# A change to a kernel

A Trainium2 kernel in raw Bass. Each change is traced through the code before it is run; then its result is given, and at the end why.

## The inputs

From the reference program:

~~~python
kernel_name = 'mk_decoder_postln_d1_seqx_r4_9ecaa2'
~~~

The reference program's inputs, by name, type and shape:

~~~text
x: float32 [4, 1024, 256]
ctx_1024: float32 [4, 77, 256]
mask_BxS2_if0: int32 [4, 77]
L0_attn_wq: float32 [1024, 256]
L0_attn_bq: float32 [1024]
L0_attn_wk: float32 [1024, 256]
L0_attn_bk: float32 [1024]
L0_attn_wv: float32 [1024, 256]
L0_attn_bv: float32 [1024]
L0_attn_wo: float32 [256, 1024]
L0_attn_bo: float32 [256]
L0_xattn_Wk: float32 [256, 256]
L0_xattn_bk: float32 [256]
L0_xattn_Wv: float32 [256, 256]
L0_xattn_bv: float32 [256]
L0_xattn_Wq: float32 [256, 256]
L0_xattn_bq: float32 [256]
L0_xattn_Woff: float32 [80, 256]
L0_xattn_boff: float32 [80]
L0_xattn_Wo: float32 [256, 256]
L0_xattn_bo: float32 [256]
L0_ffn_clip_x: float32 [1]
L0_ffn_clip_down: float32 [1]
L0_ffn_w_gate: float32 [704, 256]
L0_ffn_w_up: float32 [704, 256]
L0_ffn_w_down: float32 [256, 704]
~~~

## The kernel

This version passes the check below. Parts that the changes do not touch are left out, as marked.

~~~python
import concourse.bass as bass
import numpy as np
from concourse import mybir
from contextlib import ExitStack
F32 = mybir.dt.float32
F32R = mybir.dt.float32r
BF16 = mybir.dt.bfloat16
ALU = mybir.AluOpType
ACT = mybir.ActivationFunctionType
AX = mybir.AxisListType
B, S, E = 4, 1024, 256
H, D = 16, 64
P = 128
HALF = D // 2
GH = P // HALF
NG = H // GH
GROUPS = B * NG
KT = E // P
TT = S // P
BANK = 512
GC = GH * D
CT = GC // P
# ... lines 23 to 33 left out
OUT_UNITS = 2
# ... lines 35 to 38 left out
PBUF = 4
# ... lines 40 to 65 left out
def attention(nc, dram, y, psum):
    ctx = ExitStack()
    with ctx:
        def sb(name, shape, dt=F32):
            return ctx.enter_context(nc.sbuf_tensor(name, shape, dt))
        def sem(name):
            return ctx.enter_context(nc.semaphore(name))
# ... lines 73 to 76 left out
        wo = sb("wo", [P, CT, E])
# ... lines 78 to 81 left out
        ident = sb("ident", [P, P], BF16)
# ... lines 83 to 95 left out
        drow = sb("den_rows", [P, S])
        dcol = sb("dcol", [P, 2, TT])
        rcol = sb("rcol", [P, 2, TT])
# ... lines 99 to 104 stand in the diff
        s_tab = [sem("rotary_first_half_loaded"), sem("rotary_second_half_loaded")]
        s_first = [sem("x_first_half_loaded"), sem("x_second_half_loaded")]
        s_top = sem("first_operands_loaded")
        s_y = sem("y_loaded")
# ... lines 109 to 112 left out
        s_set = sem("constants_set")
# ... lines 114 to 139 left out
        s_rcol = sem("sums_inverted")
        s_rrow = sem("inverses_stored")
        s_rden = sem("inverses_broadcast")
# ... lines 143 to 148 stand in the diff
        def slot(kind, n, u):
            return ring[place[kind, n, u] % SLOTS]
        def wait_slot(pe, kind, n, u):
# ... lines 152 to 165 left out
            elif kind == "out":
                pe.wait_ge(s_res, OUT_UNITS * n + u + 1)
# ... lines 168 to 174 left out
        def _(sp):
            def load_qk_weights(i):
                sp.dma_start(wqk[:, :, :], dram["wqk"][i % NG]).then_inc(s_wqk, 16)
                sp.dma_start(bqk[:, :], dram["bqk"][i % NG]).then_inc(s_wqk, 16)
            def load_v_weights(i):
                sp.dma_start(wv[:, :, :], dram["wv"][i % NG]).then_inc(s_wv, 16)
                sp.dma_start(bv[:, :], dram["bv"][i % NG].partition_broadcast(P)).then_inc(s_wv, 16)
            def load_x(b):
                sp.dma_start(xT[:, :, :], dram["xT"][b]).then_inc(s_x, 16)
            def stack(p, tokens, loaded):
                for hh in range(2):
                    for eo in range(2):
                        dst = ops[p][D * hh + HALF * eo:D * hh + HALF * (eo + 1), :, tokens].bitcast(F32)
                        src = turned[D * p + HALF * hh:D * p + HALF * (hh + 1), eo, :, tokens]
                        sp.dma_start(dst, src).then_inc(loaded, 16)
            def spread_inverses(n):
# ... lines 191 to 195 left out
                for hh, rows in enumerate(HEADS):
                    sp.dma_start(rden[rows, :], rows_dram[n % 2, hh].partition_broadcast(D)).then_inc(s_rden, 16)
            load_qk_weights(0)
            for hf, tokens in enumerate(HALVES):
                sp.dma_start(xT[:, :, tokens], dram["xT"][0][:, :, tokens]).then_inc(s_first[hf], 16)
                sp.dma_start(rot[:, :, tokens], dram["rot"][:, :, tokens]).then_inc(s_tab[hf], 16)
# ... lines 202 to 207 stand in the diff
            stack(0, HALVES[1], s_ops[0])
            sp.wait_ge(s_qk_done, QK_UNITS)
            load_qk_weights(1)
            sp.wait_ge(s_xs, X_PIECES)
            load_x(1)
            sp.dma_start(y[:, :, :], dram["x"].rearrange("b (t p) e -> p (b t) e", p=P)).then_inc(s_y, 16)
            for i in range(GROUPS):
# ... lines 215 to 218 left out
                if i == 0:
# ... lines 220 to 222 left out
                    sp.dma_start(wo[:, :, :], dram["wo"][0]).then_inc(s_wo, 16)
# ... lines 224 to 233 left out
                if i:
                    sp.wait_ge(s_out, OUT_UNITS * i)
                    sp.dma_start(wo[:, :, :], dram["wo"][i % NG]).then_inc(s_wo, 16)
                spread_inverses(n)
                if i + 2 < GROUPS:
# ... lines 239 to 241 left out
                    if (i + 2) % NG == 0 and (i + 2) // NG + 1 < B:
                        sp.wait_ge(s_xs, X_PIECES * ((i + 2) // NG + 1))
# ... lines 244 to 246 left out
        def _(pe):
            def project_qk(i, u):
                if u == 0:
                    if i == 0:
                        pe.wait_ge(s_wqk, 32)
                    else:
                        pe.wait_ge(s_wqks, i)
                        pe.wait_ge(s_xs, X_PIECES * (i // NG + 1))
# ... lines 255 to 346 left out
            def weigh(n, u):
                i, p = divmod(n, 2)
# ... lines 349 to 356 left out
                for hh, rows in enumerate(HEADS):
                    last = nc.tensor.matmul(obank[rows, hf, a - hf * BANK:BANK], vals[i % 2][:, kt, 2 * p + hh, :],
# ... lines 359 to 361 left out
            def sums(n):
# ... lines 363 to 365 left out
                for hf in range(2):
                    for hh, rows in enumerate(HEADS):
                        last = nc.tensor.matmul(dst[rows, hf, :], ones[:, :],
                                                acc[n % 2][:, hh, hf * BANK:(hf + 1) * BANK], start=True, stop=True)
                last.then_inc(s_den, 1)
            for u in range(QK_UNITS):
# ... lines 372 to 378 stand in the diff
            for n in range(PAIRS):
                i, p = divmod(n, 2)
                for m in range(STEPS):
# ... lines 382 to 459 left out
        def _(dve):
            V = nc.vector
            def rotate(i, u):
# ... lines 463 to 465 left out
                src = slot("qk", i, u)
# ... lines 467 to 485 left out
                V.tensor_tensor(tu[:, 0, :], tu[:, 0, :], od, ALU.subtract).then_inc(s_term, 1)
                V.tensor_tensor(tu[:, 1, :], tu[:, 1, :], ev, ALU.add).then_inc(s_rot, 1)
            highs = [0]
            def split(raw, hi, lo, done):
# ... lines 490 to 492 left out
                V.tensor_tensor(lo, raw, hi.bitcast(F32), ALU.subtract).then_inc(done, 1)
# ... lines 494 to 505 left out
            def values(i, u):
# ... lines 507 to 509 left out
                src = slot("v", i, u)
                V.tensor_tensor(vals[i % 2][:, u * (TT // 2):(u + 1) * (TT // 2), :, :].rearrange("p t h d -> p t (h d)"),
                                src.rearrange("p a (t c) -> p (a t) c", c=GC),
                                bv[:, :].unsqueeze(1).broadcast_to([P, TT // 2, GC]), ALU.add).then_inc(s_vals, 1)
            def maximum(n, c):
# ... lines 515 to 517 left out
                src = slot("max", n, c)
                dst = maxb[:, :, qt - TT // 2] if hf else maxa[:, :, qt]
                if c in MASKED:
                    corner = src[:, :, width - P:width]
                    V.tensor_tensor(corner, corner, later[:, :].unsqueeze(1).broadcast_to([P, 2, P]), ALU.add)\
                     .then_inc(s_mmask, 1)
                    dve.wait_ge(s_mmask, len(MASKED) * n + MASKED.index(c) + 1)
                V.reduce_max(dst, src[:, :, 0:width], AX.X).then_inc(s_mread, 1)
            def negate(n):
# ... lines 527 to 530 left out
                V.tensor_scalar(negz[:, :, :, 0], maxa[:, :, :], -1.0, None, ALU.mult).then_inc(s_neg, 1)
# ... lines 532 to 535 left out
            def normalise(n):
                i, p = divmod(n, 2)
                if p == 0:
                    dve.wait_ge(s_out, OUT_UNITS * i)
                dve.wait_ge(s_rden, 32 * (n + 1))
                dve.wait_ge(s_oc, 2 * (n + 1))
# ... lines 542 to 555 stand in the diff
            for u in range(V_UNITS):
# ... lines 557 to 563 stand in the diff
            negate(0)
            for n in range(PAIRS):
                i, p = divmod(n, 2)
                for m in range(STEPS):
# ... lines 568 to 586 left out
                    if p == 1 and m >= 4 and i % NG == 2 and i // NG + 1 < B:
                        for piece in range(2):
                            split_x(i // NG + 1, 2 * (m - 4) + piece)
                    if m == 2 and n:
# ... lines 591 to 596 stand in the diff
                residual(GROUPS - 1, u)
        @block.gpsimd
        def _(pool):
            G = nc.gpsimd
            def mask_probs(n, u):
                pool.wait_ge(s_exp, NU * n + u + 1)
                block = probs[u % PBUF][:, :, 0:P]
                G.affine_select(block, block, [[0, 2], [1, P]], ALU.is_ge, 0.0, base=0, channel_multiplier=-1)\
                 .then_inc(s_tri, 1)
            def add_probs(n, u):
# ... lines 607 to 615 left out
                src = probs[u % PBUF][:, :, 0:width]
                if kt == 0:
                    G.tensor_copy(dst, src).then_inc(s_acc, 1)
# ... lines 619 to 624 stand in the diff
            pool.wait_ge(s_set, 3)
# ... lines 626 to 631 stand in the diff
                        if u in DIAGONAL:
# ... lines 633 to 638 stand in the diff
HK = H * NK
HG = 4
NHG = H // HG
PIECES = 3
# ... lines 643 to 648 stand in the diff
SOFT_AT = 0
GATHER_AT = [(2, 1), (2, 3), (3, 1), (3, 3)]
AHEAD = [[0, 1], [2], [3], [4]]
FIRST_UNITS = [("x1T", 0), ("x1T", 1), ("kv", 0), ("qT", 0), ("qT", 1), ("off", 0), ("q", 0), ("q", 1), ("i0", 0)]
LAST_UNITS = [("cT", 0), ("cT", 1), ("out", 0), ("out", 1)]
EARLIER_AT = {(4, 0): ("cT", 0), (4, 2): ("cT", 1), (5, 0): ("out", 0), (5, 2): ("out", 1)}
LATER_AT = {(6, 0): ("x1T", 0), (6, 2): ("x1T", 1), (7, 1): ("kv", 0), (8, 0): ("qT", 0), (8, 2): ("qT", 1),
            (9, 1): ("off", 0), (10, 0): ("q", 0), (10, 2): ("q", 1), (14, 3): ("i0", 0)}
LOCATE_AT = [(9, 2), (9, 3), (10, 1), (10, 3), (11, 1), (11, 3), (12, 1), (12, 3), (13, 1), (13, 3)]
def unit_at(b, h, u):
    if b and (h, u) in EARLIER_AT:
        kind, i = EARLIER_AT[h, u]
        return kind, b - 1, i
    if b + 1 < XB and (h, u) in LATER_AT:
        kind, i = LATER_AT[h, u]
        return kind, b + 1, i
    return None
def sample_order():
    order = [(kind, 0, i) for kind, i in FIRST_UNITS]
    for b in range(XB):
# ... lines 669 to 674 left out
    return order + [(kind, XB - 1, i) for kind, i in LAST_UNITS]
class Steps:
    def __init__(self, eng, sem, base):
        self.eng, self.sem, self.base, self.n = eng, sem, base, 0
    def done(self, ins):
        ins.then_inc(self.sem, 1)
# ... lines 681 to 683 left out
    def then(self, ins):
        self.done(ins)
        self.settle()
def cross_attention(nc, dram, y, psum):
    ctx = ExitStack()
    with ctx:
        def sb(name, shape, dt=F32):
            return ctx.enter_context(nc.sbuf_tensor(name, shape, dt))
        def sem(name):
            return ctx.enter_context(nc.semaphore(name))
        wq = sb("xwq", [P, KT, E])
        wkv = sb("xwkv", [P, KT, 2 * E])
# ... lines 696 to 705 stand in the diff
        identb = sb("xidentb", [P, P], BF16)
        power = sb("x_power", [P, TT])
        ctxT = sb("xctxT", [P, 2, KT, P])
# ... lines 709 to 712 left out
        qT = sb("qT", [P, KT, S])
        q = [sb(f"xq{n}", [P, TT, E]) for n in range(2)]
# ... lines 715 to 718 left out
        kvt = sb("kvt", [P, 2, E])
        pieces = [[sb(f"piece{n}_{m}", [P, H, 4, HD], BF16) for n in range(PIECES)] for m in range(2)]
        dx = [sb(f"dx{n}", [P, TT, HK]) for n in range(2)]
        off = [sb(f"off{n}", [P, TT, HK]) for n in range(3)]
        i0b = sb("i0b", [P, TT, NHG, RG], BF16)
        i0T = sb("i0T", [P, NHG // 2, S], BF16)
        near = sb("near", [P, 2 * HG * NK, P], BF16)
# ... lines 726 to 729 left out
        soft = [sb(f"soft{n}", [P, HG * TT, NK]) for n in range(2)]
        smax = sb("smax", [P, HG * TT])
        ssum = sb("ssum", [P, HG * TT])
# ... lines 733 to 738 stand in the diff
        s_prep = sem("vector_prepares")
        s_var1 = sem("x1_variances_ready")
        s_dev1 = sem("x1_variances_raised")
        s_std1 = sem("x1_deviations_ready")
# ... lines 743 to 749 stand in the diff
        s_x1Tc = sem("x1T_copied")
        s_len = sem("lengths_ready")
# ... lines 752 to 789 left out
        ROUNDS = XB * NHG
        HEADS_ALL = XB * H
        def slot(kind, b, i):
            return sam[place[kind, b, i] % 2]
        def batch_rows(b, t):
# ... lines 795 to 808 stand in the diff
                load_context(b + 1)
        @block.tensor
        def _(pe):
            def wait_slot(kind, b, i):
# ... lines 813 to 820 left out
                elif kind == "kv":
                    pe.wait_ge(s_kvr, b + 1)
                elif kind == "qT":
# ... lines 824 to 828 left out
                elif kind == "i0":
# ... lines 830 to 834 left out
            def broadcast(n, k):
                m = NK * n + k
                b, h = divmod(n, H)
                hg, j = divmod(h, HG)
# ... lines 839 to 842 left out
                for hf in range(2):
                    last = nc.tensor.matmul(bc[m % 2][:, hf * BANK:(hf + 1) * BANK],
                                            near[:, HG * NK * (hg % 2) + NK * j + k, :],
                                            i0T[:, hg // 2, hf * BANK:(hf + 1) * BANK], start=True, stop=True)
                last.then_inc(s_bc, 1)
            def sample(n, u):
                b, h = divmod(n, H)
# ... lines 850 to 855 left out
                for t in range(2):
                    tok = (2 * u + t) * P
                    for k in range(NK):
                        out = dst[:, t, 0:2 * W].rearrange("p (s k c) -> p s k c", s=2, k=NK)[:, :, k, :]
                        for p in range(PIECES):
                            last = nc.tensor.matmul(out, onehot[:, n % 2, k, tok:tok + P],
                                                    pieces[b % 2][p][:, h, :, :].rearrange("p (s c) d -> p s (c d)", s=2),
# ... lines 863 to 869 stand in the diff
                    last = nc.tensor.transpose(dst[:, t // 4, t % 4 * P:(t % 4 + 1) * P],
                                               y[:, b * TT + t, kt * P:(kt + 1) * P], ident[:, :])
                last.then_inc(s_x1T, 1)
            def project_kv(b):
                pe.wait_ge(s_in, 32 * (b + 1))
                wait_slot("kv", b, 0)
                dst = slot("kv", b, 0)
                for v in range(2):
                    for kt in range(KT):
                        last = nc.tensor.matmul(dst[:, v, :], ctxT[:, v, kt, :], wkv[:, kt, :],
                                                start=kt == 0, stop=kt == KT - 1)
                last.then_inc(s_kv, 1)
            def project_qT(b, et):
                pe.wait_ge(s_x1Tc, KT * (b + 1))
                wait_slot("qT", b, et)
                dst = slot("qT", b, et)
                for hf in range(2):
                    for kt in range(KT):
                        last = nc.tensor.matmul(dst[:, hf, :], wq[:, kt, et * P:(et + 1) * P],
# ... lines 889 to 910 left out
            def transpose_i0(b):
                pe.wait_ge(s_i0b, b + 1)
                wait_slot("i0", b, 0)
# ... lines 914 to 928 left out
            def project_out(b, hf):
# ... lines 930 to 932 left out
                for t in range(TT // 2):
                    tok = (hf * TT // 2 + t) * P
                    for kt in range(KT):
                        last = nc.tensor.matmul(dst[:, t // 2, t % 2 * E:(t % 2 + 1) * E], tT[:, kt, tok:tok + P],
                                                wo[:, kt, :], start=kt == 0, stop=kt == KT - 1)
                last.then_inc(s_wo, 1)
            def unit(kind, b, i):
                if kind == "x1T":
                    transpose_x1(b, i)
                elif kind == "kv":
                    project_kv(b)
                elif kind == "qT":
# ... lines 945 to 949 left out
                elif kind == "i0":
                    transpose_i0(b)
                elif kind == "cT":
# ... lines 953 to 960 stand in the diff
            for n in range(HEADS_ALL):
                b, h = divmod(n, H)
# ... lines 963 to 970 left out
            for kind, i in LAST_UNITS:
                unit(kind, XB - 1, i)
        @block.scalar
        def _(act):
            A = nc.scalar
# ... lines 976 to 983 left out
            def copy_values(n, u):
                r, j = divmod(n, HG)
# ... lines 986 to 993 left out
            def copy_unit(kind, b, i):
# ... lines 995 to 999 left out
                elif kind == "qT":
# ... lines 1001 to 1003 left out
                    A.activation(qT[:, i, :], wide(kind, b, i), ACT.Identity, bias=bq_col[:, i:i + 1]).then_inc(s_qTc, 1)
# ... lines 1005 to 1008 left out
                elif kind == "i0":
# ... lines 1010 to 1012 left out
                    A.activation(i0T[:, :, :], slot(kind, b, 0).bitcast(BF16), ACT.Copy).then_inc(s_i0T, 1)
                elif kind == "cT":
# ... lines 1015 to 1022 stand in the diff
            for n in range(HEADS_ALL):
                b, h = divmod(n, H)
                r, j = divmod(n, HG)
                for u in range(UNITS):
                    use = unit_at(b, h, u)
                    if use and use[0] == "i0" and n + 1 < HEADS_ALL:
# ... lines 1029 to 1041 left out
            for kind, i in LAST_UNITS:
                copy_unit(kind, XB - 1, i)
        @block.vector
        def _(dve):
# ... lines 1046 to 1048 left out
            def over(ap, shape):
                return ap.broadcast_to(shape)
            def statistics(b, tiles):
                for t in tiles:
                    st.done(V.bn_stats(stats[:, t, :], batch_rows(b, t)))
            def aggregate(n, s_var):
                st.settle()
                for t in range(TT):
                    ins = V.bn_aggr(mv[n][:, t, :], stats[:, t, :])
                ins.then_inc(s_var, 1)
            def normalise(b, n, tiles):
                for t in tiles:
# ... lines 1061 to 1071 stand in the diff
                else:
                    st.done(ins)
            def x2_normalise(b, tiles):
                dve.wait_ge(s_std2, b + 1)
                st.done(normalise(b, 1, tiles))
            def residual(b, hf):
                dve.wait_ge(s_x1b, b + 1)
                dve.wait_ge(s_wo, 2 * b + hf + 1)
                rows_b = y[:, b * TT + 4 * hf:b * TT + 4 * hf + 4, :]
                V.tensor_tensor(rows_b, slot("out", b, hf).rearrange("p h (t e) -> p (h t) e", e=E), rows_b, ALU.add)\
                 .then_inc(s_done, 1)
            def x2_statistics(b, tiles):
                dve.wait_ge(s_done, 2 * b + tiles[-1] // 4 + 1)
                statistics(b, tiles)
            def lengths(b):
                dve.wait_ge(s_in, 32 * (b + 1))
                st.then(V.tensor_copy(maskf[:, :], mask[:, :]))
                st.then(V.tensor_reduce(length[:, 0:1], maskf[:, :], AX.X, ALU.add))
                st.then(V.tensor_scalar(length[:, 0:1], length[:, 0:1], -1.0, float(M - 1), ALU.mult, ALU.add))
                V.reciprocal(length[:, 1:2], length[:, 0:1]).then_inc(s_len, 1)
            def scale_kv(b):
                dve.wait_ge(s_kv, b + 1)
                dve.wait_ge(s_pieces, b)
                src = slot("kv", b, 0)
                kvb = bkv.rearrange("p (s e) -> p s e", s=2)
                for v in range(2):
                    ins = V.tensor_tensor(kvt[:, :, :], src[:, v, :].rearrange("p (s e) -> p s e", s=2), kvb, ALU.add)
                    if v:
                        ins.then_inc(s_kvr, 1)
# ... lines 1101 to 1103 left out
                    for s in range(2):
                        ins = V.tensor_scalar(kvd[:, :, 2 * s + v, :], kvt[:, s, :].rearrange("p (h d) -> p h d", d=HD),
                                              valid[:, v:v + 1], 0.5 if s else 0.5 * HD ** -0.5, ALU.mult, ALU.mult)
                        if v and s:
                            ins.then_inc(s_kvd, 1)
# ... lines 1109 to 1112 left out
            def read_off(b):
                dve.wait_ge(s_off, b + 1)
                src = slot("off", b, 0)
                for hf in range(2):
                    ins = V.tensor_tensor(dx[b % 2][:, 4 * hf:4 * hf + 4, :],
                                          src[:, hf, 0:4 * HK].rearrange("p (t n) -> p t n", n=HK),
                                          over(boff.unsqueeze(1), [P, 4, HK]), ALU.add)
                    if hf:
                        ins.then_inc(s_offr, 1)
                    else:
                        st.done(ins)
            def locate(b, part):
# ... lines 1125 to 1159 left out
                else:
                    V.tensor_tensor(i0b[:, :, :, 2 * HG * NK:3 * HG * NK], c.rearrange("p t (g n) -> p t g n", g=NHG),
                                    d.rearrange("p t (g n) -> p t g n", g=NHG), ALU.subtract).then_inc(s_i0b, 1)
            def multiply(n, u):
# ... lines 1164 to 1171 left out
                V.tensor_tensor(prod[u % 2][:, :, :].rearrange("p t (k d) -> p t k d", d=HD),
                                slot("s", n, u)[:, :, 0:W].rearrange("p t (k d) -> p t k d", d=HD),
                                over(qh, [P, 2, 2 * NK, HD]), ALU.mult).then_inc(s_prod, 1)
            def reduce_(n, u):
                r, j = divmod(n, HG)
                dve.wait_ge(s_prod, UNITS * n + u + 1)
                V.tensor_reduce(sc[:, r % 2, j, 2 * u:2 * u + 2, :],
                                prod[u % 2][:, :, :].rearrange("p t (k d) -> p t k d", d=HD),
                                AX.X, ALU.add).then_inc(s_red, 1)
# ... lines 1181 to 1183 left out
            def softmax(r):
# ... lines 1185 to 1191 left out
                for j in range(HG):
                    scg = sc[:, r % 2, j, :, :].rearrange("p t (k c) -> p t k c", c=2)
                    sm.done(V.tensor_tensor(s4[1][:, j, :, :], s4[0][:, j, :, :], scg[:, :, :, 0], ALU.add))
                sm.settle()
                sm.then(V.tensor_reduce(smax[:, :], soft[1][:, :, :], AX.X, ALU.max))
                V.tensor_tensor(soft[0][:, :, :], soft[1][:, :, :],
                                over(smax[:, :].unsqueeze(2), [P, HG * TT, NK]), ALU.subtract).then_inc(s_sub, 1)
            def weights(r):
                dve.wait_ge(s_e, r + 1)
                sm.then(V.tensor_reduce(ssum[:, :], soft[1][:, :, :], AX.X, ALU.add))
                sm.then(V.reciprocal(smax[:, :], ssum[:, :]))
                sm.then(V.tensor_tensor(wgt[:, :, :, 0], soft[1][:, :, :],
                                        over(smax[:, :].unsqueeze(2), [P, HG * TT, NK]), ALU.mult))
                for j in range(HG):
                    rows_ = slice(j * TT, (j + 1) * TT)
                    ins = V.tensor_tensor(wgt[:, rows_, :, 1], wgt[:, rows_, :, 0], dx_of(r, j), ALU.mult)
                ins.then_inc(s_w, 1)
            def gather(r, j):
                b, hg = divmod(r, NHG)
# ... lines 1211 to 1214 left out
                ins = V.tensor_reduce(
                    ctx2[:, :, h * HD:(h + 1) * HD],
                    vs[:, r % 2, j, :, :].rearrange("p t (k c d) -> p t d k c", k=NK, c=2)[:, :, :, :, 0],
                    AX.X, ALU.add)
# ... lines 1219 to 1231 stand in the diff
                        locate(b + 1, LOCATE_AT.index((h, u)))
                if b:
                    if h == 6 and u in (1, 2):
                        x2_statistics(b - 1, range(4 * (u - 1), 4 * u))
                    if (h, u) == (6, 3):
                        aggregate(1, s_var2)
                    if h == 8:
                        x2_normalise(b - 1, range(2 * u, 2 * u + 2))
            def read_unit(kind, b, i):
                if kind == "kv":
                    scale_kv(b)
                elif kind == "off":
                    read_off(b)
                elif kind == "out":
# ... lines 1246 to 1256 stand in the diff
                locate(0, part)
            for n in range(HEADS_ALL):
                b, h = divmod(n, H)
                r, j = divmod(n, HG)
# ... lines 1261 to 1279 left out
            for hf in range(2):
                residual(XB - 1, hf)
                x2_statistics(XB - 1, range(4 * hf, 4 * hf + 4))
            aggregate(1, s_var2)
            x2_normalise(XB - 1, range(TT))
            st.settle()
# ... lines 1286 to 1302 stand in the diff
                G.tensor_scalar(rstd[1][:, :], mv[1][:, :, 1], EPS, None, ALU.add).then_inc(s_dev2, 1)
                pool.wait_ge(s_dev2, b + 1)
                G.tensor_tensor(rstd[1][:, :], rstd[1][:, :], power[:, :], ALU.pow).then_inc(s_std2, 1)
            def split_kv(b):
# ... lines 1307 to 1310 left out
                G.tensor_tensor(both[:, :, :, 1, :], both[:, :, :, 1, :], both[:, :, :, 0, :], ALU.subtract)\
# ... lines 1312 to 1314 left out
                for p in range(PIECES):
                    piece = pieces[b % 2][p][:, :, :, :].rearrange("p h c d -> p (h c d)")
                    ins = G.tensor_copy(piece, left)
                    if p == PIECES - 1:
                        ins.then_inc(s_pieces, 1)
                    else:
                        ins.then_inc(s_diff, 1)
                        pool.wait_ge(s_diff, (2 * PIECES - 1) * b + 2 * p + 2)
                        G.tensor_tensor(left, left, piece, ALU.subtract).then_inc(s_diff, 1)
                        pool.wait_ge(s_diff, (2 * PIECES - 1) * b + 2 * p + 3)
            def weigh_values(r):
                pool.wait_ge(s_w, r + 1)
                pool.wait_ge(s_vc, UNITS * HG * (r + 1))
                for j in range(HG):
                    v = vs[:, r % 2, j, :, :].rearrange("p t (k d) -> p (t k) d", d=HD)
                    w = wgt[:, j * TT:(j + 1) * TT, :, :].rearrange("p t k c -> p (t k c)").unsqueeze(2)
                    G.tensor_tensor(v, v, w.broadcast_to([P, TT * NK * 2, HD]), ALU.mult).then_inc(s_wm, 1)
                    pool.wait_ge(s_wm, HG * r + j + 1)
                    pair = vs[:, r % 2, j, :, :].rearrange("p t (k c d) -> p (t k) c d", k=NK, c=2)
# ... lines 1334 to 1348 stand in the diff
                if b:
                    x2_deviations(b - 1)
                if b + 1 < XB:
# ... lines 1352 to 1359 stand in the diff
INNER = 704
IT = (INNER + P - 1) // P
IN_ROWS = [min(P, INNER - P * it) for it in range(IT)]
QMAX = 127.0
# ... lines 1364 to 1371 left out
def feed_forward(nc, dram, out, y, psum):
    ctx = ExitStack()
    with ctx:
        def sb(name, shape, dt=F32):
            return ctx.enter_context(nc.sbuf_tensor(name, shape, dt))
        def sem(name):
            return ctx.enter_context(nc.semaphore(name))
        ident = sb("f_ident", [P, P])
        identb = sb("f_identb", [P, P], BF16)
# ... lines 1381 to 1386 left out
        wq = [sb("q_gate", [P, IT, E], BF16), sb("q_up", [P, IT, E], BF16), sb("q_down", [P, KT, INNER], BF16)]
# ... lines 1388 to 1442 left out
        s_res = sem("results_ready")
# ... lines 1444 to 1448 left out
        def _(sp):
            full = (IT - 1) * P
            for n, name in enumerate(("w_gate", "w_up")):
                sp.dma_start(raw[n][:, 0:IT - 1, :], dram[name][0:full].rearrange("(t p) e -> p t e", p=P))\
                  .then_inc(s_load, 16)
                sp.dma_start(raw[n][0:INNER - full, IT - 1, :], dram[name][full:INNER]).then_inc(s_load, 16)
            sp.dma_start(raw[2][:, :, :], dram["w_down"].rearrange("(t p) i -> p t i", p=P)).then_inc(s_load, 16)
            sp.dma_start(ident[:, :], dram["identf"]).then_inc(s_load, 16)
            sp.dma_start(identb[:, :], dram["ident"]).then_inc(s_load, 16)
            sp.dma_start(clips[:, :], dram["clips"].partition_broadcast(P)).then_inc(s_load, 16)
# ... lines 1459 to 1462 left out
            with sp.Fori(0, OUT_PAIRS // 2) as n:
                for par in range(2):
                    m = 2 * n + par
                    sp.wait_ge(s_res, FREE + m + 1)
# ... lines 1467 to 1471 left out
        def _(pe):
            T = nc.tensor
            pe.wait_ge(s_load, 16 * 8)
            def everywhere(n):
                pe.wait_ge(s_top, n + 1)
                T.transpose(psum[0:1, 7, 0:P], top[:, n:n + 1], ident[:, :]).then_inc(s_topt, 1)
# ... lines 1478 to 1496 left out
            T.transpose(psum[0:KT, 6, 0:P], wscale[2][:, :], ident[:, :]).then_inc(s_dt, 1)
# ... lines 1498 to 1511 left out
            T.matmul(psum[:, 6, 0:E], ones[:, :], drow[:, :], start=True, stop=True).then_inc(s_dt, 1)
# ... lines 1513 to 1537 left out
        def _(act):
            A = nc.scalar
            act.wait_ge(s_load, 16 * 8)
            act.sem_inc(s_res, FREE)
# ... lines 1542 to 1552 left out
            A.activation(downT[:, 4, :], bank[:, 0:E], ACT.Copy).then_inc(s_wc, 1)
# ... lines 1554 to 1591 left out
            def normalised(m, par):
                act.wait_ge(s_var, m + 1)
                act.wait_ge(s_store[par], 16 * (m // 2 + 1))
                for t in range(2):
                    ins = A.activation(res[par][:, t, :], z[par][:, t, :], ACT.Identity,
                                       bias=shift[par][:, t:t + 1], scale=rstd[par][:, t:t + 1])
                ins.then_inc(s_res, 1)
# ... lines 1599 to 1613 left out
        def _(dve):
# ... lines 1615 to 1637 left out
            for n in range(3):
# ... lines 1639 to 1655 left out
                for rows_, tiles in parts_:
                    ins = V.tensor_scalar(wq[n][rows_, tiles, :], whole(raw[n][rows_, tiles, :]), QMAX, -QMAX - 1.0,
                                          ALU.min, ALU.max)
                ins.then_inc(s_wq, 1)
            for n in range(2):
                for rows_, tiles in ((slice(0, P), slice(0, IT - 1)), (slice(0, r), slice(IT - 1, IT))):
                    ins = V.tensor_scalar(winv[n][rows_, tiles], wscale[n][rows_, tiles], ascale[rows_, 0:1], None,
                                          ALU.mult)
                ins.then_inc(s_scale, 1)
# ... lines 1665 to 1676 left out
            with dve.Fori(0, NCK) as c:
                for it, r in enumerate(IN_ROWS):
                    dve.wait_ge(s_silu, IT * c + it + 1)
                    V.scalar_tensor_tensor(out=h[0:r, it, bass.ds(c * TOK, TOK)], in0=psum[0:r, 2 * (it % 2) + 1, :],
                                           scalar=winv[1][0:r, it:it + 1], in1=silu[it % 2][0:r, :],
                                           op0=ALU.mult, op1=ALU.mult).then_inc(s_h, 1)
# ... lines 1683 to 1699 left out
            def finish(m, par, ahead):
                dve.wait_ge(s_down, m + 1)
                dve.wait_ge(s_res, m + 1)
                V.tensor_tensor(z[par][:, :, :], psum[:, par, :].rearrange("p (t e) -> p t e", e=E),
                                dtab[:, :].unsqueeze(1).broadcast_to([P, 2, E]), ALU.mult).then_inc(s_z, 1)
# ... lines 1705 to 1713 left out
                for t in range(2):
                    ins = V.bn_aggr(mv[par][:, t, :], stats[:, t, :])
                ins.then_inc(s_agg, 1)
# ... lines 1717 to 1726 left out
        def _(pool):
            G = nc.gpsimd
            def deviations(m, par):
                pool.wait_ge(s_agg, m + 1)
                pool.wait_ge(s_res, m + 1)
                pool.sem_inc(s_go, 1)
                G.tensor_scalar(rstd[par][:, :], mv[par][:, :, 1], EPS, None, ALU.add).then_inc(s_dev, 1)
                G.tensor_scalar(shift[par][:, :], mv[par][:, :, 0], -1.0, None, ALU.mult).then_inc(s_neg, 1)
                pool.wait_ge(s_dev, 2 * m + 1)
                G.tensor_tensor(rstd[par][:, :], rstd[par][:, :], power[:, :], ALU.pow).then_inc(s_dev, 1)
                pool.wait_ge(s_dev, 2 * m + 2)
                pool.wait_ge(s_neg, m + 2)
                G.tensor_tensor(shift[par][:, :], shift[par][:, :], rstd[par][:, :], ALU.mult).then_inc(s_var, 1)
            G.memset(power[:, :], -0.5).then_inc(s_neg, 1)
# ... lines 1741 to 1750 left out
def rope_tables():
    B, S, E, H, D, P = 4, 1024, 256, 16, 64, 128
# ... lines 1753 to 1777 left out
def lay_cross_attention(ctx, mask, attn_bo, Wk, bk, Wv, bv, Wq, bq, Woff, boff, Wo, bo):
# ... lines 1779 to 1784 left out
    ref = np.tile(np.arange(-3, 2, dtype=np.float32), 16)
    o["rows"] = c(np.concatenate([attn_bo, bo, bk, bv, boff, ref])[None])
    p = np.arange(128)
    cols = np.zeros((128, 11), np.float32)
# ... lines 1789 to 1795 left out
    near = np.zeros((128, 40, 128), np.float32)
# ... lines 1797 to 1810 left out
def kernel(**inputs):
# ... lines 1812 to 1822 left out
    dram = {n: nc.dram_tensor("in_" + n, v.shape, mybir.dt.from_np(v.dtype), kind="ExternalInput").ap()
# ... lines 1824 to 1828 left out
~~~

## The check

Each version is built for the chip and then run in the instruction-level simulator with its race detector on. The run must end, and the outputs must be finite and agree with the reference within bounds. A version can fail by a data race, a semaphore race, a deadlock, NaN or inf, wrong values, a read of memory that it has not written, or a refusal by the build. The simulator fills memory that was never written with NaN and refuses most reads of bytes that still belong to an earlier tile.

## Change 1, to the kernel above

~~~diff
--- before.py
+++ after.py
@@ -99,6 +99,11 @@
         rows_dram = nc.dram_tensor("inverse_rows", (2, 2, S), F32).ap()
         rden = sb("rden", [P, S])
         ctxT = sb("ctxT", [P, CT, S])
+        out_bias = sb("out_bias", [P, E])
+        a_stats = sb("a_stats", [P, TT, 6])
+        a_mv = sb("a_mv", [P, TT, 2])
+        a_rstd = sb("a_rstd", [P, TT])
+        a_power = sb("a_power", [P, TT])
         ring = [psum[:, 2 * n:2 * n + 2, :] for n in range(SLOTS)]
         obank = psum[:, 2 * SLOTS:2 * SLOTS + 2, :]
         s_const = sem("const_loaded")
@@ -143,6 +148,12 @@
         s_norm = sem("outputs_normalised")
         s_out = sem("out_projected")
         s_res = sem("residual_added")
+        s_yb = sem("y_biased")
+        s_as = sem("a_statistics")
+        s_avar = sem("a_variances_ready")
+        s_adev = sem("a_variances_raised")
+        s_astd = sem("a_deviations_ready")
+        s_ax1 = sem("a_rows_normalised")
         block = ctx.enter_context(nc.Block())
         order = slot_order()
         place = {use: k for k, use in enumerate(order)}
@@ -202,6 +213,7 @@
             load_v_weights(0)
             for dst, src in ((ident, "ident"), (later, "later")):
                 sp.dma_start(dst[:], dram[src]).then_inc(s_const, 16)
+            sp.dma_start(out_bias[:, :], dram["rows"][:, 0:E].partition_broadcast(P)).then_inc(s_const, 16)
             sp.wait_ge(s_rot, 2)
             stack(0, HALVES[0], s_top)
             sp.wait_ge(s_rot, QK_UNITS)
@@ -372,7 +384,7 @@
                 project_qk(0, u)
             for u in range(V_UNITS):
                 project_v(0, u)
-            pe.wait_ge(s_const, 16 * 2)
+            pe.wait_ge(s_const, 16 * 3)
             pe.wait_ge(s_set, 5)
             for c in range(NCH):
                 max_chunk(0, c)
@@ -542,14 +554,32 @@
                 V.tensor_tensor(ctxT[:, p, :], osum[p][:, :], rden[:, :], ALU.mult).then_inc(s_norm, 1)
             def residual(i, u):
                 b = i // NG
+                dst = y[:, b * TT + u * (TT // 2):b * TT + (u + 1) * (TT // 2), :]
+                if i % NG == 0:
+                    dve.wait_ge(s_y, 16)
+                    V.tensor_tensor(dst, dst, out_bias[:, :].unsqueeze(1).broadcast_to([P, TT // 2, E]), ALU.add)\
+                     .then_inc(s_yb, 1)
+                    dve.wait_ge(s_yb, OUT_UNITS * b + u + 1)
                 dve.wait_ge(s_out, OUT_UNITS * i + u + 1)
                 if i:
                     dve.wait_ge(s_res, OUT_UNITS * (i - 1) + u + 1)
-                else:
-                    dve.wait_ge(s_y, 16)
-                dst = y[:, b * TT + u * (TT // 2):b * TT + (u + 1) * (TT // 2), :]
                 V.tensor_tensor(dst, dst, slot("out", i, u).rearrange("p h (t e) -> p (h t) e", e=E), ALU.add)\
                  .then_inc(s_res, 1)
+            def row_statistics(b, half):
+                dve.wait_ge(s_res, OUT_UNITS * NG * (b + 1))
+                for t in range(4 * half, 4 * half + 4):
+                    V.bn_stats(a_stats[:, t, :], y[:, b * TT + t, :]).then_inc(s_as, 1)
+                if half:
+                    dve.wait_ge(s_as, TT * (b + 1))
+                    for t in range(TT):
+                        ins = V.bn_aggr(a_mv[:, t, :], a_stats[:, t, :])
+                    ins.then_inc(s_avar, 1)
+            def normalise_rows(b, half):
+                dve.wait_ge(s_astd, b + 1)
+                for t in range(4 * half, 4 * half + 4):
+                    ins = V.tensor_scalar(y[:, b * TT + t, :], y[:, b * TT + t, :], a_mv[:, t, 0:1], a_rstd[:, t:t + 1],
+                                          ALU.subtract, ALU.mult)
+                ins.then_inc(s_ax1, 1)
             for u in range(QK_UNITS):
                 rotate(0, u)
             dve.wait_ge(s_wv, 32)
@@ -557,7 +587,7 @@
                 values(0, u)
             for piece in range(X_PIECES):
                 split_x(0, piece)
-            dve.wait_ge(s_const, 16 * 2)
+            dve.wait_ge(s_const, 16 * 3)
             dve.wait_ge(s_set, 5)
             for c in range(NCH):
                 maximum(0, c)
@@ -591,6 +621,11 @@
                         invert(n - 1)
                     if m == 4 and n:
                         normalise(n - 1)
+                    b = i // NG - 1
+                    if m == 4 and b >= 0 and i % NG == 1:
+                        row_statistics(b, p)
+                    if m == 4 and b >= 0 and p == 0 and i % NG >= 2:
+                        normalise_rows(b, i % NG - 2)
             invert(PAIRS - 1)
             normalise(PAIRS - 1)
             for u in range(OUT_UNITS):
@@ -619,6 +654,13 @@
                 else:
                     pool.wait_ge(s_acc, k)
                     G.tensor_tensor(dst, dst, src, ALU.add).then_inc(s_acc, 1)
+            def deviations(b):
+                pool.wait_ge(s_avar, b + 1)
+                if b:
+                    pool.wait_ge(s_ax1, 2 * b)
+                G.tensor_scalar(a_rstd[:, :], a_mv[:, :, 1], EPS, None, ALU.add).then_inc(s_adev, 1)
+                pool.wait_ge(s_adev, b + 1)
+                G.tensor_tensor(a_rstd[:, :], a_rstd[:, :], a_power[:, :], ALU.pow).then_inc(s_astd, 1)
             G.memset(ones[:, :], 1.0).then_inc(s_set, 1)
             G.memset(negz[:, :, :, :], 0.0).then_inc(s_set, 1)
             G.memset(first[:, :], 0.0).then_inc(s_set, 1)
@@ -626,6 +668,8 @@
             G.memset(first[0:1, :], 1.0).then_inc(s_set, 1)
             pool.wait_ge(s_set, 4)
             G.memset(first[D:D + 1, :], 1.0).then_inc(s_set, 1)
+            G.memset(a_power[:, :], -0.5).then_inc(s_set, 1)
+            pool.wait_ge(s_set, 6)
             for n in range(PAIRS):
                 for m in range(STEPS):
                     for u in (2 * m, 2 * m + 1):
@@ -633,6 +677,9 @@
                             mask_probs(n, u)
                     for u in (2 * m, 2 * m + 1):
                         add_probs(n, u)
+                i, p = divmod(n, 2)
+                if i >= NG and i % NG == 1 and p == 1:
+                    deviations(i // NG - 1)
 M = 77
 NK = 5
 HD = E // H
@@ -643,6 +690,7 @@
 MAGIC = 1.5 * 2.0 ** 23
 EPS = 1e-5
 XB = B
+LATE = XB - 1
 UNITS = TT // 2
 RG = 64
 SQUARE_STEP = 1.5 * 2.0 ** 28
@@ -696,10 +744,10 @@
         woff = sb("xwoff", [P, KT, HK])
         wo = sb("xwo", [P, KT, E])
         bq_col = sb("bq_col", [P, KT])
-        rows = sb("rows", [P, 2 * E + 2 * E + 2 * HK])
-        bo1, bo2 = (rows[:, n * E:(n + 1) * E] for n in range(2))
-        bkv = rows[:, 2 * E:4 * E]
-        boff, ref = (rows[:, 4 * E + n * HK:4 * E + (n + 1) * HK] for n in range(2))
+        rows = sb("rows", [P, E + 2 * E + 2 * HK])
+        bo2 = rows[:, 0:E]
+        bkv = rows[:, E:3 * E]
+        boff, ref = (rows[:, 3 * E + n * HK:3 * E + (n + 1) * HK] for n in range(2))
         cols = sb("cols", [P, TT + 3])
         loc, valid = cols[:, 0:TT], cols[:, TT + 1:TT + 3]
         ident = sb("xident", [P, P])
@@ -733,6 +781,7 @@
         wgt = sb("wgt", [P, HG * TT, NK, 2])
         ctx2 = sb("ctx2", [P, TT, E])
         s_const = sem("x_const_loaded")
+        s_ident = sem("x_identity_loaded")
         s_in = sem("context_loaded")
         s_set = sem("i0_rows_set")
         s_pow = sem("power_set")
@@ -743,7 +792,7 @@
         s_var2 = sem("x2_variances_ready")
         s_dev2 = sem("x2_variances_raised")
         s_std2 = sem("x2_deviations_ready")
-        s_y1 = sem("y_biased")
+        s_near = sem("coefficients_loaded")
         s_x1 = sem("x1_ready")
         s_x1b = sem("x1_biased")
         s_x1T = sem("x1_transposed")
@@ -795,14 +844,17 @@
             return y[:, b * TT + t, :]
         @block.sync
         def _(sp):
-            for dst, src in ((wq, "xwq"), (wkv, "xwkv"), (woff, "xwoff"), (wo, "xwo"), (bq_col, "bq_col"),
-                             (cols, "cols"), (ident, "identf"), (identb, "ident"), (near, "near")):
-                sp.dma_start(dst[:], dram[src]).then_inc(s_const, 16)
-            sp.dma_start(rows[:, :], dram["rows"].partition_broadcast(P)).then_inc(s_const, 16)
+            sp.dma_start(ident[:], dram["identf"]).then_inc(s_ident, 16)
+            sp.dma_start(wkv[:], dram["xwkv"]).then_inc(s_const, 16)
             def load_context(b):
                 sp.dma_start(ctxT[:, :, :, :], dram["xctxT"][b]).then_inc(s_in, 16)
                 sp.dma_start(mask[:, :], dram["mask"][b].partition_broadcast(P)).then_inc(s_in, 16)
             load_context(0)
+            for dst, src in ((wq, "xwq"), (woff, "xwoff"), (bq_col, "bq_col"), (cols, "cols")):
+                sp.dma_start(dst[:], dram[src]).then_inc(s_const, 16)
+            sp.dma_start(rows[:, :], dram["rows"][:, E:].partition_broadcast(P)).then_inc(s_const, 16)
+            for dst, src in ((identb, "ident"), (near, "near"), (wo, "xwo")):
+                sp.dma_start(dst[:], dram[src]).then_inc(s_near, 16)
             for b in range(XB - 1):
                 sp.wait_ge(s_kv, b + 1)
                 sp.wait_ge(s_len, b + 1)
@@ -863,7 +915,8 @@
                                                     start=p == 0, stop=p == PIECES - 1, skip_group_check=True)
                 last.then_inc(s_sam, 1)
             def transpose_x1(b, kt):
-                pe.wait_ge(s_x1, b + 1)
+                if b == LATE:
+                    pe.wait_ge(s_x1, 1)
                 wait_slot("x1T", b, kt)
                 dst = slot("x1T", b, kt)
                 for t in range(TT):
@@ -953,8 +1006,12 @@
                     transpose_out(b, i)
                 else:
                     project_out(b, i)
-            pe.wait_ge(s_const, 16 * 10)
+            pe.wait_ge(s_ident, 16)
             for kind, i in FIRST_UNITS:
+                if kind == "kv":
+                    pe.wait_ge(s_const, 16 * 6)
+                if kind == "i0":
+                    pe.wait_ge(s_near, 16 * 3)
                 unit(kind, 0, i)
             for k in range(NK):
                 broadcast(0, k)
@@ -1015,8 +1072,9 @@
                     act.wait_ge(s_c2t, KT * b + i + 1)
                     act.wait_ge(s_qT, KT * min(b + 2, XB))
                     A.activation(tT[:, i, :], wide(kind, b, i), ACT.Copy).then_inc(s_c2T, 1)
-            act.wait_ge(s_const, 16 * 10)
             for kind, i in FIRST_UNITS:
+                if kind == "qT":
+                    act.wait_ge(s_const, 16 * 6)
                 copy_unit(kind, 0, i)
             for k in range(NK):
                 make_onehot(0, k)
@@ -1061,11 +1119,8 @@
                     ins = V.tensor_scalar(batch_rows(b, t), batch_rows(b, t), mv[n][:, t, 0:1], rstd[n][:, t:t + 1],
                                           ALU.subtract, ALU.mult)
                 return ins
-            def x1_statistics(b, tiles):
-                dve.wait_ge(s_y1, b + 1)
-                statistics(b, tiles)
             def x1_normalise(b, tiles):
-                dve.wait_ge(s_std1, b + 1)
+                dve.wait_ge(s_std1, 1)
                 ins = normalise(b, 0, tiles)
                 if tiles[-1] == TT - 1:
                     ins.then_inc(s_x1, 1)
@@ -1219,13 +1274,14 @@
                 if j == HG - 1:
                     ins.then_inc(s_c2, 1)
             def between(b, h, u):
-                if b + 1 < XB:
+                if b + 1 == LATE:
                     if h == 0 and u in (1, 2):
-                        x1_statistics(b + 1, range(4 * (u - 1), 4 * u))
+                        statistics(b + 1, range(4 * (u - 1), 4 * u))
                     if (h, u) == (0, 3):
                         aggregate(0, s_var1)
                     if h == 3:
                         x1_normalise(b + 1, range(2 * u, 2 * u + 2))
+                if b + 1 < XB:
                     if (h, u) == (7, 3):
                         lengths(b + 1)
                     if (h, u) in LOCATE_AT:
@@ -1246,11 +1302,8 @@
                     residual(b, i)
             V.memset(i0b[:, :, :, :], 1.0).then_inc(s_set, 1)
             dve.wait_ge(s_set, 1)
-            dve.wait_ge(s_const, 16 * 10)
-            x1_statistics(0, range(TT))
-            aggregate(0, s_var1)
             lengths(0)
-            x1_normalise(0, range(TT))
+            dve.wait_ge(s_const, 16 * 6)
             scale_kv(0)
             read_off(0)
             for part in range(len(LOCATE_AT)):
@@ -1286,17 +1339,14 @@
         @block.gpsimd
         def _(pool):
             G = nc.gpsimd
-            def bias_y(b):
-                rows_b = y[:, b * TT:(b + 1) * TT, :]
-                G.tensor_tensor(rows_b, rows_b, bo1.unsqueeze(1).broadcast_to([P, TT, E]), ALU.add).then_inc(s_y1, 1)
             def bias_x1(b):
                 rows_b = y[:, b * TT:(b + 1) * TT, :]
                 pool.wait_ge(s_x1T, KT * (b + 1))
                 G.tensor_tensor(rows_b, rows_b, bo2.unsqueeze(1).broadcast_to([P, TT, E]), ALU.add).then_inc(s_x1b, 1)
-            def x1_deviations(b):
-                pool.wait_ge(s_var1, b + 1)
+            def x1_deviations():
+                pool.wait_ge(s_var1, 1)
                 G.tensor_scalar(rstd[0][:, :], mv[0][:, :, 1], EPS, None, ALU.add).then_inc(s_dev1, 1)
-                pool.wait_ge(s_dev1, b + 1)
+                pool.wait_ge(s_dev1, 1)
                 G.tensor_tensor(rstd[0][:, :], rstd[0][:, :], power[:, :], ALU.pow).then_inc(s_std1, 1)
             def x2_deviations(b):
                 pool.wait_ge(s_var2, b + 1)
@@ -1334,15 +1384,12 @@
                     G.tensor_tensor(pair[:, :, 0, :], pair[:, :, 0, :], pair[:, :, 1, :], ALU.add).then_inc(s_wv, 1)
             G.memset(power[:, :], -0.5).then_inc(s_pow, 1)
             pool.wait_ge(s_pow, 1)
-            pool.wait_ge(s_const, 16 * 10)
-            bias_y(0)
-            x1_deviations(0)
+            pool.wait_ge(s_const, 16 * 6)
             split_kv(0)
             bias_x1(0)
-            bias_y(1)
             for b in range(XB):
-                if b + 1 < XB:
-                    x1_deviations(b + 1)
+                if b + 1 == LATE:
+                    x1_deviations()
                 if b:
                     weigh_values(NHG * b - 1)
                 weigh_values(NHG * b)
@@ -1352,8 +1399,6 @@
                     bias_x1(b + 1)
                     split_kv(b + 1)
                 weigh_values(NHG * b + 1)
-                if b + 2 < XB:
-                    bias_y(b + 2)
                 weigh_values(NHG * b + 2)
             weigh_values(ROUNDS - 1)
             x2_deviations(XB - 1)
~~~

### Trace

1. Hunks in order.
- attention: new SBUF `out_bias` [128,256], `a_stats`, `a_mv`, `a_rstd`, `a_power`; six new semaphores.
- SP: a third load on `s_const` (`out_bias`); PE and DVE waits go from 32 to 48.
- `residual` adds the bias when `i % NG == 0`; new `row_statistics`, `normalise_rows` on DVE, called at `m == 4`.
- Pool: `deviations`, a sixth `s_set` increment (memset of `a_power`), a call after odd pairs.
- cross_attention: `LATE = 3`; `rows` loses its first E columns; `s_ident`, `s_near` added, `s_y1` removed.
- Loads reordered and spread over `s_ident` (1), `s_const` (6), `s_near` (3); PE, ACT, DVE and Pool waits follow.
- x1 statistics and normalisation are kept for batch 3 only; `bias_y` removed.

2. Constants. HALF=32, GH=4, NG=4, GROUPS=16, TT=8, KT=2, OUT_UNITS=2. `divmod(n, 2)` gives two pairs per group.

3. `s_set` in attention. Pool issues: memsets `ones`, `negz`, `first` (counts 1 to 3), `pool.wait_ge(s_set, 3)`, memset `first[0:1, :]` (4), `pool.wait_ge(s_set, 4)`, memset `first[D:D + 1, :]` (increment A). In the passing version A was the last increment, and `pe.wait_ge(s_set, 5)` and `dve.wait_ge(s_set, 5)` waited for the full total. The change places `G.memset(a_power[:, :], -0.5).then_inc(s_set, 1)` (increment B) right after A, with no wait between them. The total becomes 6, but the PE and DVE waits stay at 5, as the context lines of both hunks show.

4. Can B alone bring the count from 4 to 5? The Trainium skill (GPSIMD Engine Reference) states that a core starts the next instruction once its own share is finished, and that consecutive Pool instructions are no barrier between cores. It also states that an instruction completes only when all eight cores have signalled, idle ones included. A writes partition 64, owned by core 4; B covers all 128 partitions, so it needs core 4 too, and core 4 takes A first. B's completion therefore needs core 4 to have passed A in its FIFO. That argues for A completing first, but the Trainium skill does not say outright that completion increments of two Pool instructions arrive in issue order. The remaining waits in this kernel at partial counts on one engine's increments (`pool.wait_ge(s_dev, 2 * m + 1)`, `s_acc`) rely on single-engine counting as well. Both increments come from one engine's instruction stream, unlike DMA increments. The suspicion stays open as a possible semaphore race, not a certain one.

5. `a_power` read: `pool.wait_ge(s_set, 6)` precedes the loop, so the pow in `deviations` sees the memset finished.

6. `s_const` in attention: three DMAs, 48, all waiters at 48. `out_bias` is first read in `residual(0, u)`, after DVE's `wait_ge(s_const, 16 * 3)`. `dram["rows"][:, 0:E]` is `attn_bo`, first in the concatenation.

7. `s_yb`: incremented for i = 0, 4, 8, 12 with u = 0, 1; the wait `OUT_UNITS * b + u + 1` gives 1, 2, then 3, 4, up to 8. Matches. The bias write precedes the residual add through that wait. The `y` load is covered by `s_y` at 16.

8. `row_statistics(b, p)` at i = 4b+5, waits `s_res >= 8(b+1)`: for b=0, residuals of groups 0 to 3. `s_res` is incremented by DVE itself, so these must be issued earlier. The in-loop call of `residual` is left out; the tail runs `normalise(PAIRS - 1)` then `residual(15, u)`, and `normalise(n)` with p=0 waits `s_out >= 2i`, with `normalise(8)` at n=9. Residuals of group 3 lying later than n=10, m=4 is not shown by any printed line. `s_as` reaches 8(b+1) after both halves.

9. Does `bn_aggr` overwrite `a_mv` while it is still read? For b=0: aggregation at n=11; Pool `deviations(0)` after pair 11 waits `s_avar >= 1`; `normalise_rows(0, 0)` at n=12 and `(0, 1)` at n=14 wait `s_astd >= 1`. For b=1: `bn_aggr` at n=19 writes `a_mv`. Pool's read of `a_mv` completed before `s_adev` 1, which precedes `s_astd` 1, which DVE waited on. DVE's own reads in `normalise_rows(0, ·)` are earlier instructions on the FIFO DVE queue; no wait on `s_ax1` is made by DVE, but DVE later waits `s_res >= 16` and `s_as >= 16`, its own later completions. `a_stats` rewriting at n=18 follows the `s_astd` wait, which descends from `s_avar`. `a_rstd` rewriting by Pool waits `s_ax1 >= 2b`. These pairs are ordered.

10. Deadlock between Pool and DVE? Pool blocks after pair 11 until DVE passes n=11, m=4; DVE blocks at n=12, m=4 until Pool finishes pair 11, which needs exponentials up to those of pair 11. DVE has by then finished its pair-11 work. `s_ax1 >= 2` at pair 19 was met at n=14. For b=2: i=13, 14, 15, all inside the loop. No cycle appears.

11. `EPS` is defined at module level after `attention`, resolved at call time. Pool `pow` and `tensor_scalar` touch SBUF only.

12. Cross-attention counts. `s_const`: `wkv`, `wq`, `woff`, `bq_col`, `cols`, `rows` = 96 = `16 * 6`. `s_near` 48, `s_ident` 16. `rows` width 256+512+160 = 928; source 1184−256 = 928. Slices `bo2`, `bkv`, `boff`, `ref` keep their contents.

13. First readers. PE: `ident` after `s_ident`; `wkv`, `wq`, `woff` after 96 at "kv"; `identb`, `near`, `wo` after 48 at "i0". ACT: `bq_col` after 96 at "qT"; x1T copies need no constant; `make_onehot` follows. DVE: `lengths(0)` reads only `mask`, waiting `s_in >= 32`. SP issues `load_context(1)` only after `s_kv` and `s_len`, so 32 is unambiguous. `scale_kv(0)` follows the 96 wait.

14. Batch 3. `between(2, …)` runs statistics, `aggregate(0, s_var1)` once, Pool `x1_deviations()` at b=2, `s_std1` 1, `s_x1` 1, PE waits it at `transpose_x1(3, ·)`. `stats` is shared with x2 statistics at h=6; reuse at (2,0,1) follows `x2_normalise(0)`'s `s_std2` wait. `mv[0]`, `rstd[0]` are written before reading. Batches 0 to 2 depend on the boundary between the two blocks, already relied on for `y` from `residual`; those lines are left out. The bias for batch 3 is added at i=12.

15. SBUF growth in attention is 1024+192+64+32+32 bytes per partition; the total cannot be formed.

16. Weighing. Counts, shapes and values agree everywhere traced. The one open point is the pair of waits at `s_set >= 5` with six increments, possible rather than certain, as a semaphore race. The riskiest access is PE's use of `first` after that wait, closed only by core 4's FIFO taking A before B. The forecast is a pass, with the semaphore race as the main alternative.

Verdict before the run: it passes the check (chance of passing: 60 in 100).

### Result

The version failed with a data race.

~~~text
RaceCondition: Serialization hazard (Pool instruction with Q7 core 0 writing SBUF partitions 64-79 then Pool instruction with Q7 core 4 writing SBUF partitions 64-79): the earlier instruction is Pool instruction #9 and engine Pool is only synchronized with Pool instructions through #8 when the current instruction issues; two Q7 cores both reading, or both writing, the same 16 SBUF partitions at the same time can corrupt data and hang the Pool engine (seen on trn2 hardware). Make the Pool engine wait for the earlier instruction's completion before it issues the current one.
Earlier instruction:
I-12702 :  PL Memset wait:S[constants_set]>=4 out=[dt.bfloat16@first_rows_set+8192:[[128, 1], [1, 128]]] mode=Const constant=16256  update:S[constants_set]++1
Current instruction:
I-12703 :  PL Memset out=[dt.float32@a_power_set:[[8, 128], [1, 8]]] mode=Const constant=3204448256  update:S[constants_set]++1
~~~

## Trying a fix

The message sets Pool instruction #9, the memset of `first[D:D + 1, :]`, against the next one, the memset of `a_power`. Offset 8192 over a row of 128 elements is partition 64. The cores are counted from the operand's start partition, so core 0 writes 64-79 for #9; `a_power` starts at partition 0, so core 4 writes those partitions. Step 4 wrongly gives both to core 4, in one FIFO. `pool.wait_ge(s_set, 4)` covers only #8. The added `a_power` memset set the fault off by following #9 without a wait. A repair must have Pool wait for #9 before that memset: the fifth increment of `s_set`. A wait there keeps both memsets in place. No other printed Pool compute operand starts above partition 0, so no other printed place needs the wait.

~~~diff
--- before.py
+++ after.py
@@ -669,4 +669,5 @@
             pool.wait_ge(s_set, 4)
             G.memset(first[D:D + 1, :], 1.0).then_inc(s_set, 1)
+            pool.wait_ge(s_set, 5)
             G.memset(a_power[:, :], -0.5).then_inc(s_set, 1)
             pool.wait_ge(s_set, 6)
~~~

Pool now reaches count 5 only when the memset at partition 64 has finished, so no two cores hold partitions 64-79. The sixth increment is ordered after the five that PE and DVE count. The total stays 6, no memory is added, and Pool waits only on its own earlier work. The remaining risk is a second fault, in the new statistics or the split loads, hidden by this early stop. Chance of passing: 84 in 100.

The patched version passed the check.

The run confirms that the hazard is gone and shows no second fault; the patched version was not run on a chip. The wait is a cure and gives up only the overlap of the two memsets. The run does not test the `s_set` counting of PE and DVE on its own. "covers only #8" is imprecise: at count 4, Pool is synchronized through #8, earlier memsets included. "A repair must have Pool wait for #9" is too strict: the memset of `a_power` could also stand ahead of `pool.wait_ge(s_set, 3)`, with the counts 3, 4 and 5 raised by one.

## Why change 1 failed

The deciding rule is the message's: two Q7 cores must not both read, or both write, the same 16 SBUF partitions at once, even in different tensors. The core follows from the operand's start partition. The Trainium skill (GPSIMD Engine Reference) states that consecutive Pool instructions are no barrier between cores.

Before the change, `pool.wait_ge(s_set, 3)` put the whole-tensor memsets ahead of the one-row memsets. After the last one came the pair loop, where the `s_exp` wait in `mask_probs` was likely the protection; the lines that would tie `s_exp` to the fifth increment are left out.

The trace in hindsight. Step 3 found the adjacent pair but treated it as a counting question. Step 4 went wrong with "A writes partition 64, owned by core 4", and built the order of the two memsets on that one core's FIFO. It cited that Pool instructions are no barrier, yet never asked whether the two writes could overlap.

The printed `pool.wait_ge(s_set, 4)` is not called for by this rule: `first[0:1, :]` and `first[D:D + 1, :]` both go to core 0, in different blocks of 16 partitions. No run here shows that this wait is needed.

Step 16's closure by "core 4's FIFO" falls with step 4. It also named a semaphore race as the main alternative, while the run stopped at a data race between the two Pool memsets. The run did not bear on the doubt over `s_set >= 5`: in the failing version no wait stood between the fifth increment and the sixth. Whether that count alone would have failed was not run.

To carry over. When a Pool instruction is added, count the cores of each operand from its start partition, and compare it with the Pool instructions before and after it. Where two different cores would both read, or both write, the same 16 SBUF partitions, check that a wait that covers the earlier instruction's completion, or an explicit drain, lies between the two, even if the tensors differ.
